# A change to a kernel

A Trainium2 kernel in raw Bass. Each change is traced through the code before it is run; then its result is given, and at the end why.

## The inputs

From the reference program:

~~~python
kernel_name = 'mk_dlrm_tower_d1_rec_r8_09a21f'
~~~

The reference program's inputs, by name, type and shape:

~~~text
dense_ctx: float32 [1024, 16]
ids: int32 [1024, 32]
tbl_0: float32 [1000, 64]
tbl_1: float32 [1000, 64]
tbl_2: float32 [12500, 64]
tbl_3: float32 [1250, 64]
tbl_4: float32 [125000, 64]
tbl_5: float32 [125000, 64]
tbl_6: float32 [1000, 64]
tbl_7: float32 [1250, 64]
tbl_8: float32 [125000, 64]
tbl_9: float32 [1000, 64]
tbl_10: float32 [12500, 64]
tbl_11: float32 [12500, 64]
tbl_12: float32 [1000, 64]
tbl_13: float32 [1250, 64]
tbl_14: float32 [1250, 64]
tbl_15: float32 [1250, 64]
tbl_16: float32 [12500, 64]
tbl_17: float32 [12500, 64]
tbl_18: float32 [1250, 64]
tbl_19: float32 [1000, 64]
tbl_20: float32 [1250, 64]
tbl_21: float32 [12500, 64]
tbl_22: float32 [12500, 64]
tbl_23: float32 [1000, 64]
tbl_24: float32 [1250, 64]
tbl_25: float32 [1250, 64]
tbl_26: float32 [12500, 64]
tbl_27: float32 [1000, 64]
tbl_28: float32 [1000, 64]
tbl_29: float32 [1000, 64]
tbl_30: float32 [1000, 64]
tbl_31: float32 [1000, 64]
W_top1: float32 [512, 512]
b_top1: float32 [512]
W_top2: float32 [512, 256]
b_top2: float32 [256]
W_top3: float32 [256, 1]
L0_rec_W: float32 [496, 64, 64]
~~~

## The kernel

This version passes the check below. Lines that stand in the diff are not repeated here, as marked.

~~~python
from contextlib import ExitStack
import numpy as np
import concourse.bass as bass
from concourse import mybir
ALU = mybir.AluOpType
ACT = mybir.ActivationFunctionType
AX = mybir.AxisListType
F32 = mybir.dt.float32
P = 128
B = 1024
F = 32
D = 64
FP = F // 2
BANK = 512
QB = 256
QUARTERS = B // QB
QT = QB // P
TILES = B // P
NPAIR = F * (F - 1) // 2
NCTX = 16
CHUNKS = 4
SUMS = 64
H1, H2 = 512, 256
MLP_SUMS = H1 // P + H2 // P + 1
RING = 3
LAG = 2
# ... lines 27 to 35 stand in the diff
    return first_pair(i) + j - i - 1
def w_base(m):
# ... lines 38 to 52 stand in the diff
            begin[q, m] = len(work)
            ks = column_groups(m)
            columns = []
            if len(ks) % 2:
                if single is None:
                    single = (m, ks[-1])
                else:
                    columns.append(("columns", q, (single, (m, ks[-1]))))
                    single = None
# ... lines 62 to 73 stand in the diff
def z_row(v):
    return 32 * (v % 4) + 2 * (v % SUMS // 4)
def w1_rows():
    index = np.zeros((P, CHUNKS), np.int32)
    for a, slot in enumerate(column_slots()):
        for half, (m, k) in enumerate(slot):
            for odd in (0, 1):
                for j in (0, 1):
                    index[z_row(2 * a + odd) + j, half] = pair(2 * m + odd, 2 * k + j)
    of = np.zeros(2 * P, np.int32)
    for n, (m, c) in enumerate(ROW_UNITS):
        for odd in (0, 1):
# ... lines 86 to 126 stand in the diff
    ctx = ExitStack()
    with ctx:
        def sb(name, shape, dt=F32):
            return ctx.enter_context(nc.sbuf_tensor(name, shape, dt))
        def sem(name):
            return ctx.enter_context(nc.semaphore(name))
        ids_sb = sb("ids_sb", [P, TILES, F], mybir.dt.int32)
        w1_index_sb = sb("w1_index_sb", [P, CHUNKS], mybir.dt.int32)
        rows = sb("rows", [P, 2 * QT, F * D])
        w_sb = sb("w_sb", [P, W_COLUMNS, D])
        X = sb("X", [P, 2 * FP, QB])
        column_products = sb("column_products", [P, COLUMN_PRODS, 2, BANK])
        row_products = sb("row_products", [P, ROW_PRODS, 2, BANK])
        ident = sb("ident", [P, P])
        ones_window = sb("ones_window", [P, 62])
        z_nat = sb("z_nat", [P, 2 * QT, 2 * P])
        z = sb("z", [P, CHUNKS, QB])
        h1 = sb("h1", [P, H1 // P, QB])
        h2 = sb("h2", [P, H2 // P, QB])
        y = sb("y", [1, QB])
        w1_sb = sb("w1_sb", [P, CHUNKS, H1])
        w2_sb = sb("w2_sb", [P, H1 // P, H2])
        w3_sb = sb("w3_sb", [P, H2 // P])
        b1_sb = sb("b1_sb", [P, H1 // P])
        b2_sb = sb("b2_sb", [P, H2 // P])
        left = ctx.enter_context(nc.psum_tensor("left", [P, RING, 2, BANK], F32))
        turned = ctx.enter_context(nc.psum_tensor("turned", [P, BANK], F32))
        z_sum = ctx.enter_context(nc.psum_tensor("z_sum", [P, BANK], F32))
        ids_loaded = sem("ids_loaded")
        index_loaded = sem("index_loaded")
        context_loaded = [sem(f"context_loaded{b}") for b in (0, 1)]
# ... lines 158 to 164 stand in the diff
        transposed = sem("transposed")
# ... lines 166 to 212 stand in the diff
        @block.sync
        def _(sp):
            sp.dma_start(ids_sb[:, :, :], ids.rearrange("(t p) f -> p t f", p=P)).then_inc(ids_loaded, 16)
            for m in range(FP - 1, -1, -1):
                for i in (2 * m, 2 * m + 1):
                    if i < F - 1:
                        a, pairs, odd = first_pair(i), F - 1 - i, i % 2
                        column = w_base(m) + 1 + odd
                        sp.dma_start(w_sb[D * odd:D * odd + D, column:column + pairs, :],
                                     W[a:a + pairs].rearrange("p d e -> d p e")).then_inc(w_loaded[m], 16)
                if m == FP // 2:
                    sp.dma_start(w1_index_sb[:, :], w1_index).then_inc(index_loaded, 16)
            context = dense_ctx.rearrange("(q t p) f -> q p t f", p=P, t=QT)
            for q in (0, 1):
                sp.dma_start(z_nat[:, QT * q:QT * (q + 1), 2 * P - NCTX:], context[q]).then_inc(context_loaded[q], 16)
            sp.dma_start(w2_sb[:, :, :], W2.rearrange("(c p) n -> p c n", p=P)).then_inc(mlp_loaded, 16)
            with nc.allow_non_contiguous_dma(reason="a few hundred words"):
                sp.dma_start(w3_sb[:, :], W3.rearrange("(c p) n -> p (c n)", p=P)).then_inc(mlp_loaded, 16)
                sp.dma_start(b1_sb[:, :], b1.rearrange("(c p) -> p c", p=P)).then_inc(mlp_loaded, 16)
                sp.dma_start(b2_sb[:, :], b2.rearrange("(c p) -> p c", p=P)).then_inc(mlp_loaded, 16)
            for q in range(QUARTERS):
                sp.wait_ge(layer_copied, MLP_SUMS * (q + 1))
                sp.dma_start(out[q * QB:(q + 1) * QB, :].rearrange("b o -> o b"), y[:, :]).then_inc(y_stored, 16)
                if q + 2 < QUARTERS:
                    sp.dma_start(z_nat[:, q % 2 * QT:(q % 2 + 1) * QT, 2 * P - NCTX:],
                                 context[q + 2]).then_inc(context_loaded[q % 2], 16)
            sp.wait_ge(y_stored, 16 * QUARTERS)
        @block.gpsimd
        def _(pool):
            nc.gpsimd.memset(ident[:, :], 0.0).then_inc(ident_zeroed, 1)
            pool.wait_ge(ident_zeroed, 1)
            nc.gpsimd.affine_select(out=ident[:, :], in_=ident[:, :], compare_op=ALU.not_equal, fill=1.0, base=0,
                                    pattern=[[-1, P]], channel_multiplier=1).then_inc(ident_ready, 1)
            pool.wait_ge(ids_loaded, 16)
            for q in range(QUARTERS):
                if q >= 2:
                    pool.wait_ge(multiplied, work_of_quarter[q - 2])
                if q == 1:
                    pool.wait_ge(index_loaded, 16)
                    for c in range(CHUNKS):
                        pool.indirect_dma_start(
# ... lines 254 to 266 stand in the diff
            dve.wait_ge(window_ready, 1)
            nc.vector.memset(ones_window[0:D, 30:31], 1.0).then_inc(window_ready, 1)
            nc.vector.memset(ones_window[D:P, 31:32], 1.0).then_inc(window_ready, 1)
            def multiply(w):
                dve.wait_ge(projected, w + 1)
                x, s = work[w], slot["work", w] % RING
                q = x[1]
                if x[0] == "columns":
                    a = columns_before[w]
                    if a >= COLUMN_PRODS:
                        dve.wait_ge(summed, 2 * (a - COLUMN_PRODS + 1))
                    (m, k), (m2, k2) = x[2]
                    n = q % 2 * FP + k
                    if k == k2:
                        nc.vector.tensor_tensor(
                            column_products[:, a % COLUMN_PRODS, :, :].rearrange("p o (g b) -> p (o g) b", b=QB),
                            left[:, s, :, :].rearrange("p o (g b) -> p (o g) b", b=QB),
                            X[:, n:n + 1, :].to_broadcast([P, 4, QB]), ALU.mult).then_inc(multiplied, 1)
                    else:
                        nc.vector.tensor_tensor(
                            column_products[:, a % COLUMN_PRODS, :, :], left[:, s, :, :],
                            X[:, n:n + 2, :].rearrange("p g b -> p (g b)").unsqueeze(1).to_broadcast([P, 2, BANK]),
                            ALU.mult).then_inc(multiplied, 1)
                    return
                n = rows_before[w]
                if n >= ROW_PRODS:
                    wait_row_sums(dve, n - ROW_PRODS + 1)
                if x[0] == "rows":
                    t, c = x[2] % (2 * QT), x[4]
                    nc.vector.tensor_tensor(
                        row_products[:, n % ROW_PRODS, :, :], left[:, s, :, :],
                        rows[:, t:t + 1, 2 * D * c:2 * D * (c + 4)].to_broadcast([P, 2, BANK]),
# ... lines 299 to 309 stand in the diff
                z_nat_free(dve, x[1])
                if x[0] == "rows":
# ... lines 312 to 323 stand in the diff
                elif what == "rowsum":
                    row_sum(n)
# ... lines 326 to 338 stand in the diff
            def copy_z_sum(q):
                act.wait_ge(summed, SUMS * (q + 1))
                z_free(q)
# ... lines 342 to 399 stand in the diff
                        ins = nc.tensor.transpose(turned[:, column:column + P], z_nat[:, q % 2 * QT + t, P * c:P * c + P], ident[:, :])
                ins.then_inc(transposed, 1)
            def weights(odd, m, k, n):
                column = w_base(m) + 2 * (k - m)
                return w_sb[D * odd:D * odd + D, column:column + n, :].rearrange("p a e -> p (a e)")
# ... lines 405 to 411 stand in the diff
                if x[0] == "columns":
                    for g, (m, k) in enumerate(x[2]):
                        for odd in (0, 1):
                            ins = nc.tensor.matmul(left[:, s, odd, QB * g:QB * (g + 1)], weights(odd, m, k, 2),
                                                   X[D * odd:D * odd + D, q % 2 * FP + m, :], start=True, stop=True)
                elif x[0] == "rows":
                    t, m, c = x[2] % QT, x[3], x[4]
                    for odd in (0, 1):
# ... lines 420 to 430 stand in the diff
                if v == 0:
                    pe.wait_ge(window_ready, 3)
                pe.wait_ge(multiplied, w + 1)
                if v % SUMS == 0 and v:
                    pe.wait_ge(z_copied, v // SUMS)
                r, t = v % 4, v % SUMS // 4
# ... lines 437 to 472 stand in the diff
            for what, n in plan:
                if what == "x":
                    transpose_x(n)
                elif what == "work":
                    project(n)
                elif what == "sum":
# ... lines 479 to 492 stand in the diff
    nc = _bacc.Bacc("TRN2", target_bir_lowering=False, num_devices=1)
    arrays = {}
    def given(name, a):
        a = np.ascontiguousarray(a)
        arrays[f"in_{name}_dram"] = a
        return nc.dram_tensor(f"in_{name}_dram", a.shape, mybir.dt.from_np(a.dtype), kind="ExternalInput").ap()
    tables = [given(f"tbl_{f}", inputs[f"tbl_{f}"]) for f in range(F)]
    args = [given(n, inputs[n]) for n in ("L0_rec_W", "W_top1", "b_top1", "W_top2", "b_top2", "W_top3")]
    ctx_and_ids = [given(n, inputs[n]) for n in ("dense_ctx", "ids")]
    index = given("w1_rows", w1_rows())
    out = nc.dram_tensor("out_0_dram", (B, 1), F32, kind="ExternalOutput").ap()
    dlrm_tower(nc, *ctx_and_ids, tables, *args, index, out)
    r = _run(nc, [arrays], core_ids=[0])
    return r.results[0]["out_0_dram"]
~~~

## The check

Each version is built for the chip and then run in the instruction-level simulator with its race detector on. The run must end, and the outputs must be finite and agree with the reference within bounds. A version can fail by a data race, a semaphore race, a deadlock, NaN or inf, wrong values, a read of memory that it has not written, or a refusal by the build. The simulator fills memory that was never written with NaN and refuses most reads of bytes that still belong to an earlier tile.

## Change 1, to the kernel above

~~~diff
--- before.py
+++ after.py
@@ -27,9 +27,13 @@
 TURN = 8
 COLUMN_PRODS = 7
 ROW_PRODS = 4
-BATCHES = {0: [1, 1, 1, 1, 2, 2, 2, 2, 2, 2]}
-X_AHEAD = {0: 2}
-MLP_AFTER = {"zT": 6, "layer1": 10, "layer2": 13, "layer3": 15}
+FIRST_BATCHES = [4, 2] + [1] * 10
+SECOND_BATCHES = [4, 2, 2, 2, 2, 2, 2]
+X_AHEAD = 6
+X_APART = 4
+MLP_AT = [("zT", 5), (("layer1", 0), 10), (("layer1", 1), 11), (("layer1", 2), 17), (("layer1", 3), 18),
+          (("layer2", 0), 25), (("layer2", 1), 26), (("layer3", 0), 32)]
+EARLY = range(10, 2, -1)
 def first_pair(i):
     return sum(F - 1 - a for a in range(i))
 def pair(i, j):
@@ -38,15 +42,18 @@
     return sum(F - 2 * a for a in range(m))
 W_COLUMNS = w_base(FP)
 def row_chunks(m):
-    return [] if m > 11 else [12, 8] if m == 1 else [12, 7] if m == 0 else [12]
+    return [] if m > 10 else {2: [12, 7], 1: [12, 8], 0: [12, 7]}.get(m, [12])
 def column_groups(m):
     return [k for k in range(m + 1, FP) if not any(c <= k < c + 4 for c in row_chunks(m))]
 ROW_UNITS = [(m, c) for m in range(FP - 1, -1, -1) for c in row_chunks(m)]
 def merged(a, b):
     placed = [((i + 0.5) / len(c), x) for c in (a, b) for i, x in enumerate(c)]
     return [x for _, x in sorted(placed, key=lambda p: p[0])]
+def own_column(m):
+    return 16 * len(ROW_UNITS) + m // 8 * 8 + m % 2 * 4 + m % 8 // 2
 def make_work():
-    work, begin = [], {}
+    work = [("rows", 0, 0, m, c) for m in EARLY for c in row_chunks(m)]
+    begin = {}
     for q in range(QUARTERS):
         single = None
         for m in range(FP - 1, -1, -1):
@@ -62,12 +69,10 @@
                 ks = ks[:-1]
             columns += [("columns", q, ((m, k), (m, k + 1))) for k in reversed(ks[::2])]
             rows = [("rows", q, QT * q + t, m, c) for c in row_chunks(m) for t in range(QT)]
+            rows = [x for x in rows if x not in work[:len(EARLY)]]
             if m % 8 == 0:
                 rows.insert(0, ("own", q, m))
-            if (q, m) == (QUARTERS - 1, 0):
-                work += rows + columns
-                continue
-            work += merged(rows, columns)
+            work += rows + columns if (q, m) == (QUARTERS - 1, 0) else merged(rows, columns)
     return work, begin
 def column_slots():
     return [w[2] for w in make_work()[0] if w[:2] == ("columns", 0)]
@@ -86,41 +91,80 @@
             for j in range(8):
                 of[16 * n + 8 * odd + j] = pair(2 * m + odd, 2 * c + j)
     for m in range(FP):
-        of[16 * len(ROW_UNITS) + m] = pair(2 * m, 2 * m + 1)
+        of[own_column(m)] = pair(2 * m, 2 * m + 1)
     of[2 * P - NCTX:] = NPAIR + np.arange(NCTX)
     index[:, 2:] = of.reshape(2, P).T
     return index
+def summed_by_dve(n, rows_in_all):
+    return n % 3 == 0 or n >= rows_in_all - 2
 def make_plan():
     work, begin = make_work()
-    batches, at = [], {}
-    for q in range(QUARTERS):
+    batches, need = [], []
+    for t, sizes in ((0, FIRST_BATCHES), (1, SECOND_BATCHES)):
         m = FP
-        for n in BATCHES.get(q, [2] * (FP // 2)):
+        for n in sizes:
             fields = list(range(m - 1, m - 1 - n, -1))
+            batches.append((0, fields, [t]))
+            need.append(begin[0, fields[0]] if t else next((w for w, x in enumerate(work) if x[3] in fields), 0)
+                        if fields[0] in EARLY or fields[-1] in EARLY else 0 if fields[0] > 10 else len(EARLY))
             m -= n
-            at.setdefault(max(begin[q, fields[0]] - X_AHEAD.get(q, 6), 0), []).append(len(batches))
-            batches.append((q, fields))
+    for q in range(1, QUARTERS):
+        for m in range(FP - 1, 0, -2):
+            batches.append((q, [m, m - 1], [0, 1]))
+            need.append(begin[q, m])
+    at, later = {}, len(work) + X_APART
+    for n in range(len(batches) - 1, -1, -1):
+        q, fields, ts = batches[n]
+        w = need[n]
+        if q or 1 in ts:
+            w = max(min(w - (X_AHEAD if q else 2), later - (X_APART if q else 1)), 0)
+            w = max(w, len(EARLY) - 1) if not q else w
+        later = w
+        at.setdefault(w, []).insert(0, n)
     slots = [w for w, x in enumerate(work) if x[0] == "columns"]
-    plan, sums = [], 0
-    stages = {begin[q, FP - 1] + n: (what, q - 1) for q in range(1, QUARTERS) for what, n in MLP_AFTER.items()}
+    row_work = [w for w, x in enumerate(work) if x[0] != "columns"]
+    stages = {}
+    for q in range(1, QUARTERS):
+        for what, n in MLP_AT:
+            stages[begin[q, FP - 1] + n] = (what, q - 1) if what == "zT" else (what[0], (q - 1, what[1]))
+    own = [w for w, x in enumerate(work) if x[0] == "own"]
+    plan, sums, waiting = [], 0, []
+    def row_sums(most):
+        while len(waiting) > most:
+            plan.append(("rowsum", waiting.pop(0)))
     def sum_up_to(n):
         nonlocal sums
         while sums < n:
             plan.append(("sum", sums))
             sums += 1
     for w, x in enumerate(work):
+        if w in (own[0] - 3, own[1] - 3):
+            plan.append(("wT", 0 if w == own[0] - 3 else 1))
         plan += [("x", n) for n in at.get(w, [])]
         if w in stages:
+            if stages[w][0] == "zT":
+                row_sums(0)
             plan.append(stages[w])
+        if w in at or w in stages:
+            row_sums(max(len(waiting) - 1, 0))
         plan.append(("work", w))
-        if w and work[w - 1][0] != "columns":
-            plan.append(("rowsum", w - 1))
+        for back, half in ((1, 0), (2, 1)):
+            if w - back in row_work:
+                n = row_work.index(w - back)
+                if not summed_by_dve(n, len(row_work)):
+                    plan.append((f"rowsum{half}", w - back))
+                elif half == 0:
+                    waiting.append(w - back)
+        row_sums(1)
         ready = 2 * sum(s <= w - LAG for s in slots)
         if ready - sums >= TURN:
             sum_up_to(sums + TURN)
+            row_sums(0)
+    row_sums(0)
     plan += [("zT", QUARTERS - 1), ("early", QUARTERS - 1)]
     sum_up_to(2 * len(slots))
-    plan += [(f"layer{n}", QUARTERS - 1) for n in (1, 2, 3)]
+    last = QUARTERS - 1
+    plan += [("layer1", (last, n)) for n in range(4)] + [("layer2", (last, n)) for n in range(2)] + [("layer3", (last, 0))]
     return plan, work, batches
 def dlrm_tower(nc, dense_ctx, ids, tables, W, W1, b1, W2, b2, W3, w1_index, out):
     plan, work, batches = make_plan()
@@ -158,7 +202,7 @@
         w1_loaded = sem("w1_loaded")
         mlp_loaded = sem("mlp_loaded")
         w_loaded = [sem(f"w_loaded{m}") for m in range(FP)]
-        rows_gathered = [[sem(f"rows_gathered{b}_{m}") for m in range(FP)] for b in (0, 1)]
+        rows_gathered = [[sem(f"rows_gathered{t}_{m}") for m in range(FP)] for t in range(2 * QT)]
         ident_zeroed = sem("ident_zeroed")
         ident_ready = sem("ident_ready")
         window_ready = sem("window_ready")
@@ -166,47 +210,59 @@
         copied = sem("copied")
         projected = sem("projected")
         multiplied = sem("multiplied")
-        row_summed = sem("row_summed")
+        dve_summed = sem("dve_summed")
+        act_summed = sem("act_summed")
         summed = sem("summed")
         z_copied = sem("z_copied")
         layer_summed = sem("layer_summed")
         layer_copied = sem("layer_copied")
         y_stored = sem("y_stored")
-        slot, freed, use, mlp_banks = {}, [], 0, 0
-        begun = set()
-        turn = {}
+        slot, freed = {}, []
+        turn, turn_freed = {}, []
+        copies = {}
         for what, n in plan:
             if what == "work":
-                slot[what, n] = use
+                slot[what, n] = len(freed)
                 freed.append((multiplied, n + 1))
-                use += 1
-            elif what in ("x", "zT"):
-                turn[what, n] = len(turn)
-            elif what in ("early", "layer1", "layer2", "layer3") and ("layer1" if what == "early" else what, n) not in begun:
-                name = "layer1" if what == "early" else what
-                begun.add((name, n))
-                for piece in range(2 if name == "layer1" else 1):
-                    slot[name, n, piece] = use
-                    mlp_banks += 1 if name == "layer3" else 2
-                    freed.append((layer_copied, mlp_banks))
-                    use += 1
+            elif what in ("x", "zT", "wT"):
+                turn[what, n] = len(turn_freed)
+                copies[what, n] = len(copies) + 1
+                turn_freed.append((copied, len(copies)))
+            elif what == "early":
+                for piece in (0, 1):
+                    slot[what, piece] = len(freed)
+                    freed.append((layer_copied, MLP_SUMS * n + 2 * piece + 2))
+            elif what == "layer1" and n[0] < QUARTERS - 1 and n[1] % 2 == 0 or what == "layer2" and n[1] == 0 or what == "layer3":
+                turn[what, n] = len(turn_freed)
+                turn_freed.append((layer_copied, MLP_SUMS * n[0] + {"layer1": n[1] + 2, "layer2": 6, "layer3": 7}[what]))
         def claim(eng, n):
             if n >= RING:
                 eng.wait_ge(*freed[n - RING])
             return n % RING
-        batch_of = {(q, m): n for n, (q, fields) in enumerate(batches) for m in fields}
+        def claim_turned(eng, n):
+            if n:
+                eng.wait_ge(*turn_freed[n - 1])
+        x_ready = {(q, m): copies["x", n] for n, (q, fields, ts) in enumerate(batches) for m in fields}
+        first_ready = {m: copies["x", n] for n, (q, fields, ts) in enumerate(batches) if ts == [0] for m in fields}
         columns_before, rows_before = [], []
         for x in work:
             n = len(columns_before)
             columns_before.append(sum(a[0] == "columns" for a in work[:n]))
             rows_before.append(sum(a[0] != "columns" for a in work[:n]))
+        rows_in_all = sum(x[0] != "columns" for x in work)
         work_of_quarter = [sum(x[1] <= q for x in work) for q in range(QUARTERS)]
         ROWS_IN_QUARTER = len(ROW_UNITS) * QT + 2
+        def on_dve(n):
+            return summed_by_dve(n, rows_in_all)
         def wait_row_sums(eng, n):
-            eng.wait_ge(row_summed, n)
+            by_dve = sum(on_dve(i) for i in range(n))
+            if by_dve:
+                eng.wait_ge(dve_summed, by_dve)
+            if n - by_dve:
+                eng.wait_ge(act_summed, n - by_dve)
         def z_nat_free(eng, q):
             if q >= 2:
-                eng.wait_ge(transposed, turn["zT", q - 2] + 1)
+                eng.wait_ge(transposed, copies["zT", q - 2])
         def least_field(x):
             return min(m for m, k in x[2]) if x[0] == "columns" else x[3] if x[0] == "rows" else x[2]
         block = ctx.enter_context(nc.Block())
@@ -254,13 +310,13 @@
                             out=w1_sb[:, c, :], out_offset=None, in_=W1,
                             in_offset=bass.IndirectOffsetOnAxis(ap=w1_index_sb[:, c:c + 1], axis=0),
                         ).then_inc(w1_loaded, 16)
-                for m in range(FP - 1, -1, -1):
-                    for t in range(QT):
-                        for f in (2 * m, 2 * m + 1):
-                            pool.indirect_dma_start(
-                                out=rows[:, q % 2 * QT + t, f * D:(f + 1) * D], out_offset=None, in_=tables[f],
-                                in_offset=bass.IndirectOffsetOnAxis(ap=ids_sb[:, QT * q + t, f:f + 1], axis=0),
-                            ).then_inc(rows_gathered[q % 2][m], 16)
+                pairs = [(m, t) for m in range(FP - 1, -1, -1) for t in range(QT)]
+                for m, t in sorted(pairs, key=lambda a: a[1]) if q == 0 else pairs:
+                    for f in (2 * m, 2 * m + 1):
+                        pool.indirect_dma_start(
+                            out=rows[:, q % 2 * QT + t, f * D:(f + 1) * D], out_offset=None, in_=tables[f],
+                            in_offset=bass.IndirectOffsetOnAxis(ap=ids_sb[:, QT * q + t, f:f + 1], axis=0),
+                        ).then_inc(rows_gathered[q % 2 * QT + t][m], 16)
         @block.vector
         def _(dve):
             nc.vector.memset(ones_window[:, :], 0.0).then_inc(window_ready, 1)
@@ -299,11 +355,13 @@
                         ALU.mult).then_inc(multiplied, 1)
                 else:
                     m, b = x[2], q % 2 * QT
-                    own = rows[:, b:b + QT, 2 * D * m:2 * D * (m + 8)].rearrange("p t (m o d) -> p t m o d", o=2, d=D)
-                    nc.vector.tensor_tensor(
-                        row_products[:, n % ROW_PRODS, :, :].rearrange("p t (m d) -> p t m d", d=D),
-                        left[:, s, :, :].rearrange("p t (m d) -> p t m d", d=D),
-                        own[:, :, :, 1, :], ALU.mult).then_inc(multiplied, 1)
+                    own = rows[:, b:b + QT, 2 * D * m:2 * D * (m + 8)].rearrange("p t (i o d) -> p t i o d", o=4, d=D)
+                    for o in (0, 1):
+                        ins = nc.vector.tensor_tensor(
+                            row_products[:, n % ROW_PRODS, o, :].rearrange("p (t i d) -> p t i d", t=QT, d=D),
+                            left[:, s, o, :].rearrange("p (t i d) -> p t i d", t=QT, d=D),
+                            own[:, :, :, 1 + o, :], ALU.mult)
+                    ins.then_inc(multiplied, 1)
             def row_sum(w):
                 x, n = work[w], rows_before[w]
                 dve.wait_ge(multiplied, w + 1)
@@ -312,12 +370,14 @@
                     column = 16 * ROW_UNITS.index(x[3:5])
                     nc.vector.tensor_reduce(z_nat[:, x[2] % (2 * QT), column:column + 16],
                                             row_products[:, n % ROW_PRODS, :, :].rearrange("p o (j d) -> p (o j) d", d=D),
-                                            AX.X, ALU.add).then_inc(row_summed, 1)
+                                            AX.X, ALU.add).then_inc(dve_summed, 1)
                 else:
-                    column, t = 16 * len(ROW_UNITS) + x[2], x[1] % 2 * QT
-                    nc.vector.tensor_reduce(z_nat[:, t:t + QT, column:column + 8],
-                                            row_products[:, n % ROW_PRODS, :, :].rearrange("p t (m d) -> p t m d", d=D),
-                                            AX.X, ALU.add).then_inc(row_summed, 1)
+                    column, t = own_column(x[2]), x[1] % 2 * QT
+                    for o in (0, 1):
+                        ins = nc.vector.tensor_reduce(z_nat[:, t:t + QT, column + 4 * o:column + 4 * o + 4],
+                                                      row_products[:, n % ROW_PRODS, o, :].rearrange("p (t i d) -> p t i d", t=QT, d=D),
+                                                      AX.X, ALU.add)
+                    ins.then_inc(dve_summed, 1)
             for what, n in plan:
                 if what == "work":
                     multiply(n)
@@ -326,13 +386,32 @@
         @block.scalar
         def _(act):
             def copy_x(n):
-                q, fields = batches[n]
-                act.wait_ge(transposed, turn["x", n] + 1)
+                q, fields, ts = batches[n]
+                act.wait_ge(transposed, copies["x", n])
                 if q >= 2:
                     act.wait_ge(multiplied, work_of_quarter[q - 2])
-                a, b = q % 2 * FP + fields[-1], q % 2 * FP + fields[0] + 1
-                nc.scalar.activation(X[:, a:b, :], turned[:, 0:QB * (b - a)].rearrange("p (k b) -> p k b", b=QB),
+                a, b, wide = q % 2 * FP + fields[-1], q % 2 * FP + fields[0] + 1, P * len(ts)
+                nc.scalar.activation(X[:, a:b, P * ts[0]:P * ts[0] + wide],
+                                     turned[:, 0:wide * (b - a)].rearrange("p (k b) -> p k b", b=wide),
                                      ACT.Copy).then_inc(copied, 1)
+            def copy_wT(n):
+                act.wait_ge(transposed, copies["wT", n])
+                for i, m in enumerate(range(15 - 8 * n, 7 - 8 * n, -2)):
+                    ins = nc.scalar.activation(w_sb[D:P, w_base(m) + 1, :], turned[0:D, D * i:D * (i + 1)], ACT.Copy)
+                ins.then_inc(copied, 1)
+            def row_sum(w, o):
+                x, n = work[w], rows_before[w]
+                act.wait_ge(multiplied, w + 1)
+                z_nat_free(act, x[1])
+                for j in range(8):
+                    if x[0] == "rows":
+                        tile, column = x[2] % (2 * QT), 16 * ROW_UNITS.index(x[3:5]) + 8 * o + j
+                    else:
+                        tile, column = x[1] % 2 * QT + j // 4, own_column(x[2] + 2 * (j % 4) + o)
+                    product = row_products[:, n % ROW_PRODS, o, j * D:(j + 1) * D]
+                    ins = nc.scalar.activation(product, product, ACT.Copy, accum_out=z_nat[:, tile, column:column + 1])
+                if o:
+                    ins.then_inc(act_summed, 1)
             def z_free(q):
                 if q:
                     act.wait_ge(layer_summed, MLP_SUMS * (q - 1) + H1 // P)
@@ -342,58 +421,66 @@
                 nc.scalar.activation(z[:, 0:2, :], z_sum[:, :].rearrange("p (c b) -> p c b", b=QB),
                                      ACT.Copy).then_inc(z_copied, 1)
             def copy_zT(q):
-                act.wait_ge(transposed, turn["zT", q] + 1)
+                act.wait_ge(transposed, copies["zT", q])
                 z_free(q)
                 nc.scalar.activation(z[:, 2:4, :], turned[:, :].rearrange("p (c b) -> p c b", b=QB),
                                      ACT.Copy).then_inc(copied, 1)
-            def relu(what, q, piece):
-                s = slot[what, q, piece] % RING
-                n = MLP_SUMS * q + {"layer1": 0, "layer2": H1 // P}[what] + 2 * piece
+            def relu(what, q, n):
                 act.wait_ge(mlp_loaded, 64)
-                for j in (0, 1):
-                    c = 2 * piece + j
-                    to, bias = (h1, b1_sb) if what == "layer1" else (h2, b2_sb)
-                    act.wait_ge(layer_summed, n + j + 1)
-                    nc.scalar.activation(to[:, c, :], left[:, s, j, 0:QB], ACT.Relu,
-                                         bias=bias[:, c:c + 1]).then_inc(layer_copied, 1)
+                if what == "layer1":
+                    bank = left[:, slot["early", n // 2] % RING, n % 2, 0:QB] if q == QUARTERS - 1 else turned[:, n % 2 * QB:n % 2 * QB + QB]
+                    to, bias, sums = h1, b1_sb, n + 1
+                else:
+                    bank, to, bias, sums = turned[:, n * QB:n * QB + QB], h2, b2_sb, H1 // P + n + 1
+                if what == "layer2" or q < QUARTERS - 1:
+                    sums += 1 - n % 2
+                act.wait_ge(layer_summed, MLP_SUMS * q + sums)
+                nc.scalar.activation(to[:, n, :], bank, ACT.Relu, bias=bias[:, n:n + 1]).then_inc(layer_copied, 1)
             for what, n in plan:
                 if what == "x":
                     copy_x(n)
+                elif what == "wT":
+                    copy_wT(n)
+                elif what in ("rowsum0", "rowsum1"):
+                    row_sum(n, what == "rowsum1")
                 elif what == "sum" and n % SUMS == SUMS - 1:
                     copy_z_sum(n // SUMS)
                 elif what == "zT":
                     copy_zT(n)
-                elif what in ("layer1", "layer2"):
-                    for piece in range(2 if what == "layer1" else 1):
-                        relu(what, n, piece)
+                elif what in ("layer1", "layer2") and n[1] % 2:
+                    relu(what, n[0], n[1] - 1)
+                    relu(what, *n)
                 elif what == "layer3":
-                    act.wait_ge(layer_summed, MLP_SUMS * (n + 1))
-                    if n:
-                        act.wait_ge(y_stored, 16 * n)
-                    nc.scalar.activation(y[:, :], left[0:1, slot["layer3", n, 0] % RING, 0, 0:QB],
-                                         ACT.Copy).then_inc(layer_copied, 1)
+                    act.wait_ge(layer_summed, MLP_SUMS * (n[0] + 1))
+                    if n[0]:
+                        act.wait_ge(y_stored, 16 * n[0])
+                    nc.scalar.activation(y[:, :], turned[0:1, 0:QB], ACT.Copy).then_inc(layer_copied, 1)
         @block.tensor
         def _(pe):
-            def turned_free(n):
-                if n:
-                    pe.wait_ge(copied, n)
             def transpose_x(n):
-                q, fields = batches[n]
+                q, fields, ts = batches[n]
                 if n == 0:
                     pe.wait_ge(ident_ready, 1)
                 for m in fields:
-                    pe.wait_ge(rows_gathered[q % 2][m], 16 * 2 * QT * (q // 2 + 1))
-                turned_free(turn["x", n])
+                    for t in ts:
+                        pe.wait_ge(rows_gathered[q % 2 * QT + t][m], 16 * 2 * (q // 2 + 1))
+                claim_turned(pe, turn["x", n])
                 for m in fields:
-                    for t in range(QT):
-                        column = QB * (m - fields[-1]) + P * t
+                    for t in ts:
+                        column = P * len(ts) * (m - fields[-1]) + P * (t - ts[0])
                         ins = nc.tensor.transpose(turned[:, column:column + P],
                                                   rows[:, q % 2 * QT + t, 2 * D * m:2 * D * (m + 1)], ident[:, :])
+                ins.then_inc(transposed, 1)
+            def transpose_w(n):
+                claim_turned(pe, turn["wT", n])
+                for i, m in enumerate(range(15 - 8 * n, 7 - 8 * n, -2)):
+                    pe.wait_ge(w_loaded[m], 32 if m < FP - 1 else 16)
+                    ins = nc.tensor.transpose(turned[0:D, D * i:D * (i + 1)], w_sb[0:D, w_base(m) + 1, :], ident[0:D, 0:D])
                 ins.then_inc(transposed, 1)
             def transpose_z(q):
                 pe.wait_ge(context_loaded[q % 2], 16 * (q // 2 + 1))
                 wait_row_sums(pe, ROWS_IN_QUARTER * (q + 1))
-                turned_free(turn["zT", q])
+                claim_turned(pe, turn["zT", q])
                 for c in (0, 1):
                     for t in range(QT):
                         column = QB * c + P * t
@@ -405,7 +492,10 @@
             def project(w):
                 x = work[w]
                 q, s = x[1], claim(pe, slot["work", w])
-                pe.wait_ge(copied, turn["x", batch_of[q, least_field(x)]] + 1)
+                if x[0] == "rows" and x[2] == 0:
+                    pe.wait_ge(copied, first_ready[x[3]])
+                else:
+                    pe.wait_ge(copied, x_ready[q, least_field(x)])
                 if q == 0:
                     for m in [m for m, k in x[2]] if x[0] == "columns" else [x[3]] if x[0] == "rows" else range(x[2], x[2] + 8):
                         pe.wait_ge(w_loaded[m], 32 if m < FP - 1 else 16)
@@ -420,11 +510,15 @@
                         ins = nc.tensor.matmul(left[:, s, odd, :], X[D * odd:D * odd + D, q % 2 * FP + m, P * t:P * (t + 1)],
                                                weights(odd, m, c, 8), start=True, stop=True)
                 else:
+                    pe.wait_ge(copied, copies["wT", 1 - x[2] // 8])
                     for t in range(QT):
-                        for j in range(8):
-                            m = x[2] + j
-                            ins = nc.tensor.matmul(left[:, s, t, D * j:D * (j + 1)], X[0:D, q % 2 * FP + m, P * t:P * (t + 1)],
-                                                   w_sb[0:D, w_base(m) + 1, :], start=True, stop=True)
+                        for i in range(4):
+                            for o in (0, 1):
+                                m = x[2] + 2 * i + o
+                                column = D * (4 * t + i)
+                                ins = nc.tensor.matmul(left[:, s, o, column:column + D],
+                                                       X[D * o:D * o + D, q % 2 * FP + m, P * t:P * (t + 1)],
+                                                       w_sb[D * o:D * o + D, w_base(m) + 1, :], start=True, stop=True)
                 ins.then_inc(projected, 1)
             def reduce(v):
                 w = column_work[v // 2]
@@ -437,36 +531,39 @@
                 nc.tensor.matmul(z_sum[32 * r:32 * r + 32, :], ones_window[:, 30 - 2 * t:62 - 2 * t],
                                  column_products[:, v // 2 % COLUMN_PRODS, v % 2, :],
                                  start=(t == 0), stop=(t == SUMS // 4 - 1)).then_inc(summed, 1)
-            def layer1(q, chunks, begins, ends):
+            def layer1(q, n, chunks, begins, ends):
                 pe.wait_ge(w1_loaded, 16 * CHUNKS)
                 if 2 in chunks:
-                    pe.wait_ge(copied, turn["zT", q] + 1)
+                    pe.wait_ge(copied, copies["zT", q])
                 if 0 in chunks:
                     pe.wait_ge(z_copied, q + 1)
-                for piece in (0, 1):
-                    s = claim(pe, slot["layer1", q, piece]) if begins else slot["layer1", q, piece] % RING
-                    for j in (0, 1):
-                        n = 2 * piece + j
-                        for c in chunks:
-                            ins = nc.tensor.matmul(left[:, s, j, 0:QB], w1_sb[:, c, n * P:(n + 1) * P], z[:, c, :],
-                                                   start=(begins and c == chunks[0]), stop=(ends and c == chunks[-1]))
-                        if ends:
-                            ins.then_inc(layer_summed, 1)
-            def layer2(q):
+                if q == QUARTERS - 1:
+                    use = slot["early", n // 2]
+                    bank = left[:, claim(pe, use) if begins and n % 2 == 0 else use % RING, n % 2, 0:QB]
+                else:
+                    if n % 2 == 0:
+                        claim_turned(pe, turn["layer1", (q, n)])
+                    bank = turned[:, n % 2 * QB:n % 2 * QB + QB]
+                for c in chunks:
+                    ins = nc.tensor.matmul(bank, w1_sb[:, c, n * P:(n + 1) * P], z[:, c, :],
+                                           start=(begins and c == chunks[0]), stop=(ends and c == chunks[-1]))
+                if ends:
+                    ins.then_inc(layer_summed, 1)
+            def layer2(q, n):
                 pe.wait_ge(mlp_loaded, 64)
-                s = claim(pe, slot["layer2", q, 0])
-                for n in range(H2 // P):
-                    for c in range(H1 // P):
-                        if n == 0:
-                            pe.wait_ge(layer_copied, MLP_SUMS * q + c + 1)
-                        ins = nc.tensor.matmul(left[:, s, n, 0:QB], w2_sb[:, c, n * P:(n + 1) * P], h1[:, c, :],
-                                               start=(c == 0), stop=(c == H1 // P - 1))
-                    ins.then_inc(layer_summed, 1)
+                if n == 0:
+                    claim_turned(pe, turn["layer2", (q, n)])
+                for c in range(H1 // P):
+                    if n == 0:
+                        pe.wait_ge(layer_copied, MLP_SUMS * q + c + 1)
+                    ins = nc.tensor.matmul(turned[:, n * QB:(n + 1) * QB], w2_sb[:, c, n * P:(n + 1) * P], h1[:, c, :],
+                                           start=(c == 0), stop=(c == H1 // P - 1))
+                ins.then_inc(layer_summed, 1)
             def layer3(q):
-                s = claim(pe, slot["layer3", q, 0])
+                claim_turned(pe, turn["layer3", (q, 0)])
                 for c in range(H2 // P):
                     pe.wait_ge(layer_copied, MLP_SUMS * q + H1 // P + c + 1)
-                    ins = nc.tensor.matmul(left[0:1, s, 0, 0:QB], w3_sb[:, c:c + 1], h2[:, c, :],
+                    ins = nc.tensor.matmul(turned[0:1, 0:QB], w3_sb[:, c:c + 1], h2[:, c, :],
                                            start=(c == 0), stop=(c == H2 // P - 1))
                 ins.then_inc(layer_summed, 1)
             column_work = [w for w, x in enumerate(work) if x[0] == "columns"]
@@ -479,14 +576,17 @@
                     reduce(n)
                 elif what == "zT":
                     transpose_z(n)
+                elif what == "wT":
+                    transpose_w(n)
                 elif what == "early":
-                    layer1(n, [2, 3], True, False)
+                    for i in range(H1 // P):
+                        layer1(n, i, [2, 3], True, False)
                 elif what == "layer1":
-                    layer1(n, [0, 1] if n == QUARTERS - 1 else [2, 3, 0, 1], n < QUARTERS - 1, True)
+                    layer1(*n, *(([0, 1], False, True) if n[0] == QUARTERS - 1 else ([2, 3, 0, 1], True, True)))
                 elif what == "layer2":
-                    layer2(n)
+                    layer2(*n)
                 elif what == "layer3":
-                    layer3(n)
+                    layer3(n[0])
 def kernel(**inputs):
     import concourse.bacc as _bacc
     from concourse.bass_utils import run_bass_kernel_spmd as _run
~~~

### Trace

**1. The diff by hunk.**
- Constants: `FIRST_BATCHES`, `SECOND_BATCHES`, `X_AHEAD`, `X_APART`, `MLP_AT` and `EARLY` replace the old ones. `ROW_PRODS` stays 4.
- Work: `row_chunks` and the early rows reorder `work`; `own_column` and the `W_top1` indices follow.
- Plan: `summed_by_dve`, a `waiting` list, `rowsum0/1`, `wT`, and MLP stages cut per n.
- Semaphores: `rows_gathered` is now per tile (4×16); `row_summed` becomes `dve_summed` and `act_summed`; `turn_freed` guards PSUM `turned`, and `freed` guards `left`.
- Pool: tile-major gathers in quarter 0.
- DVE: the own product is in two halves (o=0,1), as is its reduce.
- ACT: `copy_x` takes part tiles; `copy_wT`, `row_sum` with `accum_out`, and a per-n `relu` are new.
- PE: `transpose_w`, own matmuls on two row halves, and layers 1 to 3 in `turned` (layer 1 of the last quarter in `left`).

**2. Work counts.** Columns for m=15..0 are 0,1,2,3,4,1,2,3,4,5,6,7,8,5,6,7, which total 64, so 32 column works. That agrees with `SUMS = 64`. Row units are 8 + 6 = 14, giving 28 rows and 2 own per quarter, or 62 works. The own columns cover 224..239, directly before the 16 context columns at 240. The odd singles pair as (14,12) on k=15 and (10,8), (6,4), (2,0) on k=11, so the `k == k2` branch holds.

**3. Own products.** For odd m, `copy_wT` writes `w_sb[D:P, w_base(m) + 1, :]`. The odd field's DMA starts at `w_base(m) + 2`, so the bytes are disjoint, and `pe.wait_ge(copied, copies["wT", 1 - x[2] // 8])` orders the read. X[D:P] times W transposed, then times field 4i+2 (`1 + o`), is the right pair. The skill's PSUM page warns about different row tiles in one bank; here o picks bank `left[:, s, o]`, so each row half has its own bank.

**4. Can an x batch fall between `(layer1, 0)` and `(layer1, 1)`?** Such a batch would wait for a relu that needs the later piece. For q≥1 the needs are base + 0,0,3,7,15,23,34,46. Working backwards through `min(w - X_AHEAD, later - X_APART)` gives base −11,−7,−3,1,9,17,28,40. The pairs sit at 10/11, 17/18 and 25/26. The x at +17 is appended before the stage at +17, so nothing splits a pair. The relu waits for both halves by `sums += 1 - n % 2`, which keeps ACT's read off the bank while PE writes.

**5. Quarter 0 batches.** Tile 0 batches sit at w=0,0,1,..,7,8,8,8; tile 1 batches at 7,9,12,18,24,33,44. Rows 0..7 are consecutive works. Row 0 goes into `waiting` after work 1 and leaves at w=2, because 2 is in `at`. Work 4 needs one sum, which is in the stream by then. Row 3 enters after work 4 and leaves at w=5, ahead of work 7. The front of the plan closes.

**6. Does DVE ever wait for a sum it has not issued?** `multiply` runs `wait_row_sums(dve, n - ROW_PRODS + 1)`, so row n needs rows 0..n−4. DVE sums rows with n%3==0. Such a row enters `waiting` after the next work is appended, and `row_sums(1)` leaves one entry behind. It leaves when the next DVE row enters, or at an `at`/stage position, or after a TURN of sums, or after the last work. The danger is where rows n+3 and n+4 are adjacent works, since `("work", w)` is appended before row n+3 enters.

**7. Row positions, from the quarter's base.** They are 5,6,7,9,10,12,14,15,17,19,21,24,26,29,32,35,38,40,42,43,45, then m=1: 46,48,50,52, then the own at 53. The index offset is 30 per quarter, divisible by 3. Adjacent pairs starting on a multiple of 3 are k=0/1, 3/4, 6/7, 18/19 and 24/25, and in the last quarter also 27/28.
- 0/1: the zT stage at +5 runs `row_sums(0)`.
- 3/4 at 9,10: k=0 entered after 6, and x at +9 pops it.
- 6/7 at 14,15: k=3 entered after 10, and the stage at +11 pops it.
- 18/19 at 42,43: k=15 entered after 36, and x at +40 pops it.

**8. Pair 24/25 at 52,53.** k=21 is at +46 and enters after work +47. In quarters 1 and 2 the next quarter's first x batch is at +51 and pops it. Quarter 3 has base 186 and no next quarter:
- largest `at` value: 226;
- largest stage: 186+32 = 218;
- `row_sums(0)` after a TURN: column works in the quarter reach 24 at +41 (flush after work +43, before k=21 enters) and 28 at +51. With `LAG = 2` the latter flush follows work +53.

Nothing pops k=21 for w=234..239.

**9. Recheck of that count.** Columns by m are 1,2,2,0,1,2,2,2,3,4,4,2 for m=13..2, totalling 25. m=1 then has columns at 47,49,51, so the 28th is at 51. `sums` moves only in eights and each quarter holds 64, so the phase is exact. Rows before +53 number 17+4+4 = 25. Work 239 is therefore row 115.

**10. Following it to the end.** At work 239 DVE runs `wait_row_sums(dve, 112)`. Rows 0..111 contain 38 multiples of 3, so it executes `eng.wait_ge(dve_summed, 38)`. Row 111 is the 38th; neither it nor anything else after row 108 has been reduced on DVE. `("rowsum", 232)` stands after `("work", 239)` in the plan, and DVE is the only engine that increments `dve_summed`. Its queue is in order, so the count stays at 37 and DVE stops. PE and ACT then run out of `multiplied`, and the last output is never stored. The DVE loop lines only dispatch the plan; the printed `multiply(n)` and `row_sum(n)` branches suffice.

**11. Remaining places.** ACT's `rowsum1` of row n follows work w_n+2, ahead of row n+4. The `copied` counts match plan order across x, wT and zT. The last quarter's early layer 1 uses four separate banks, so its open groups do not clear one another. `accum_out` goes to single SBUF columns.

**12. Weighing.** The self-wait on `dve_summed` at work 239 does not depend on timing. No earlier race or bad value was found. The forecast is a hang late in the last quarter.

Verdict before the run: it deadlocks (chance of passing: 6 in 100).

### Result

The version deadlocked.

~~~text
DeadlockException: Deadlock detected!
simulate(): machine quiescent with 5 timeline(s) still parked — deadlock:
  Core 0: DVE waits for an instruction of its own.
  Core 0: DVE is stuck at I-1815 (EventSemaphore, just before kernel.py:360): dve_summed (Sem193) is 37 and must be >= 38. DVE I-1820 (TensorReduce, kernel.py:371) would add 1, but comes 4 instructions after this wait, on the same engine; 4 more instructions would add to it.
  Core 0: ACT is stuck at I-3494 (EventSemaphore, just before kernel.py:412): multiplied (Sem192) is 239 and must be >= 240. DVE I-1817 (TensorTensor, kernel.py:360) would add 1, but comes 2 instructions after I-1815, where DVE is stuck; 8 more instructions would add to it.
  Core 0: SP is stuck at I-100 (DMACopy, kernel.py:291): layer_copied (Sem198) is 21 and must be >= 28. ACT I-3541 (Activation, kernel.py:438) would add 1, but comes 41 instructions after I-3494, where ACT is stuck; 6 more instructions would add to it.
  Core 0: PE is stuck at I-5995 (EventSemaphore, just before kernel.py:510): multiplied (Sem192) is 239 and must be >= 240. DVE I-1817 (TensorTensor, kernel.py:360) would add 1, but comes 2 instructions after I-1815, where DVE is stuck; 8 more instructions would add to it.
  Core 0: PL is stuck at I-6118 (EventSemaphore, just after kernel.py:316): barrier_Pool_Activation_PE_DVE_SP_gather (Sem96) is 0 and must be >= 4. ACT I-6109 (Drain, just after kernel.py:457) would add 1, but comes 55 instructions after I-3494, where ACT is stuck; 3 more instructions would add to it.
~~~

## Trying a fix

Step 10 found this fault: I-1815 is its wait before the own product of work 239, with `dve_summed` at 37 of 38, and I-1820 is row 111's reduce. The plan must place each queued DVE sum before the work that reuses its `ROW_PRODS` slot.

~~~diff
--- before.py
+++ after.py
@@ -148,4 +148,6 @@
         if w in at or w in stages:
             row_sums(max(len(waiting) - 1, 0))
+        while w in row_work and waiting and row_work.index(waiting[0]) <= row_work.index(w) - ROW_PRODS:
+            plan.append(("rowsum", waiting.pop(0)))
         plan.append(("work", w))
         for back, half in ((1, 0), (2, 1)):
~~~

Row 111's sum now precedes work 239; row 114's still leaves in the flush after that work, before row 118 at work 242. The loop covers every DVE row, and ACT's second halves already come two works after their row. An advanced reduce needs only an issued product and an old transpose. No counts or buffers change. The risk is a fault in the last layers or a race that the hang hid; their banks and counts recount cleanly. Chance of passing: 88 in 100.

The patched version passed the check.

The run confirms that the patch cures the deadlock and that the end of the last quarter, which the hang hid, passes; it was not run on a chip. In the plan only row 111's sum moves, from after work 239 to before it, so that one deferral is given up. The batching, the split sums and the layers in `turned` stay. No other place needs mending: all other DVE-summed rows already left in time.

## Why change 1 failed

The deciding rule is in the code: a wait must not precede the increment that it needs on the same engine. The skill's TensorE page calls DVE's queue strict FIFO, so a chip would hang too (not run there).

Before the change, the plan put each row's sum directly after the next work, so at most one lagged and the slot was always summed in time. `row_sums(1)` has no such bound: it pops by how many rows are held, not by how far the work has moved on.

The trace in hindsight. The forecast before the first run was right. Steps 8 to 10 decided it.

Recounted and agreeing: 32 column works and 62 works a quarter, row positions 46, 48, 50, 52 and 53, row 115, the 28th column at +51. Step 7 is false for quarter 0, where the early rows shift the list: rows 8 to 16 stand at works 13, 14, 16, 18, 21, 24, 27, 32 and 37, and no x batch is at 40. Row 15, due before row 19 at work 43, is popped there by the `TURN` flush after work 37. Step 7 also names the wrong event in quarters 1 to 3: the 20th column work stands at +34, so the `TURN` flush after +36 pops k=15 as soon as it has entered, and nothing is held when the x batch at +40 comes. The pair 18/19 is safe in every quarter, and the verdict does not change.

Step 6 is incomplete where it gives the rows that DVE sums as those with n%3==0: `n >= rows_in_all - 2` adds rows 118 and 119. No later row reuses their slots, so the count of 38 stands.

Step 5 checks only the front of quarter 0. Step 7 lists pair 27/28 without closing it, though the flush after +53 in step 8 does. The failing run already showed that the earlier DVE waits were met, since 239 works were multiplied. The patched version's run adds the end of the last quarter, which step 11 had only read.

To carry over. When a change delays an engine's own buffer-freeing work in a queue that keeps one item back, check, for every reuse of the buffer, that the sum it waits for is already issued. Include the last round, where the events that flushed the queue earlier no longer occur.
